# A change to a kernel

A Trainium2 kernel in raw Bass. Each change is traced through the code before it is run; then its result is given, and at the end why.

## The inputs

From the reference program:

~~~python
kernel_name = 'mk_xattn_ffn_d2_seqx_r8_1f17cd'
~~~

The reference program's inputs, by name, type and shape:

~~~text
x: float32 [8, 128, 512]
ctx_4096: float32 [8, 128, 512]
mask_1x1xSxS2_ff0: float32 [1, 1, 128, 128]
L0_xattn_Wq: float32 [512, 512]
L0_xattn_bq: float32 [512]
L0_xattn_Wk: float32 [512, 512]
L0_xattn_bk: float32 [512]
L0_ffn_W: float32 [512, 512]
L0_ffn_b: float32 [512]
L0_ffn_A: float32 [64, 512]
L0_ffn_B: float32 [512, 64]
L0_ffn_gate_w: float32 [4, 512]
L0_ffn_gate_b: float32 [4]
L1_xattn_q_proj_w: float32 [4096, 512]
L1_xattn_k_proj_w: float32 [1024, 512]
L1_xattn_v_proj_w: float32 [1024, 512]
L1_xattn_o_proj_w: float32 [512, 4096]
L1_xattn_q_norm_w: float32 [128]
L1_xattn_k_norm_w: float32 [128]
L1_ffn_gate_w: int32 [512, 1792]
L1_ffn_gate_z: int32 [4, 1792]
L1_ffn_gate_s: float32 [4, 1792]
L1_ffn_up_w: int32 [512, 1792]
L1_ffn_up_z: int32 [4, 1792]
L1_ffn_up_s: float32 [4, 1792]
L1_ffn_down_w: int32 [1792, 512]
L1_ffn_down_z: int32 [14, 512]
L1_ffn_down_s: float32 [14, 512]
~~~

## The kernel

This version passes the check below. Parts that the changes do not touch are left out, as marked.

~~~python
from contextlib import ExitStack
import concourse.bass as bass
from concourse import mybir
F32 = mybir.dt.float32
F32R = mybir.dt.float32r
I32 = mybir.dt.int32
ALU = mybir.AluOpType
ACT = mybir.ActivationFunctionType
AX_X = mybir.AxisListType.X
P = 128
T = 8
HALF = T // 2
D = 512
KT = D // P
TOK = T * P
NKV = 8
REP = 4
RANKS = (8, 16, 32, 64)
RMAX = RANKS[-1]
NR = len(RANKS)
F = 1792
UNITS = F // P
EPS = 1e-5
SCALE0 = 1.0 / float(D) ** 0.5
SCALE1 = 1.0 / float(P) ** 0.5
RING = 4
FIRST = 8
WQ0, WKEY, WFFN, WVAL = 12, 16, 24, 28
WGRP = 36
STEPS = NKV * T
DONE = T + STEPS
BODY = 2 * T
def cross_attention_ffn(nc, x, ctx, ctxT, wk0, wq0, bqk, wkey, wffn, wval, agT, bTb, gate_b, norm_w, mask,
                        wqo, ffn_w, ffn_z, up_s, gd_s, out):
    with ExitStack() as stack:
        def sb(name, shape, dt=F32):
            return stack.enter_context(nc.sbuf_tensor(name, shape, dt))
        def sem(name):
            return stack.enter_context(nc.semaphore(name))
# ... lines 40 to 44 left out
        raw = sb("raw", [P, RING, D])
        sq = sb("sq", [P, D])
        norm = sb("norm", [P, 2, D])
# ... lines 48 to 66 left out
        down_s = sb("down_s", [P, 2, KT])
# ... lines 68 to 80 left out
        QUART = KT * TOK
# ... lines 82 to 93 left out
        UW = 3 * D
        GATE, UP, DOWN = (slice(k * D, (k + 1) * D) for k in range(3))
        def unit_raw(par, which):
            a = par * (2 * UW + D) + which * UW
            return kv[:, a:a + (D if which == 2 else UW)]
        accT = kv[:, 2 * QUART:3 * QUART].rearrange("p (c n) -> p c n", c=KT)
        def unit_w(par, part):
            return split[:, par, part * D:(part + 1) * D]
        def unit_h(par, part):
            a = (2 * par + part) * TOK
            return split[:, 2:4, :].rearrange("p b n -> p (b n)")[:, a:a + TOK]
        def wbuf(b, part):
            return split[:, b, part * KT * D:(part + 1) * KT * D].rearrange("p (m n) -> p m n", m=KT)
        ctxT_hi = split[:, 2, :].rearrange("p (m n) -> p m n", m=KT)
        ctxT_lo = split[:, 3, :].rearrange("p (m n) -> p m n", m=KT)
        KQ_BANK = (0, 1, 2, 3, 6, 7)
        PV_BANK = (2, 3, 4, 5)
        WQ_BUF, WO_BUF = (1, 2), (0, 3)
# ... lines 112 to 127 left out
        def chunk_raw(c):
            if c < FIRST:
                return kv[:, 3 * QUART + c * D:3 * QUART + (c + 1) * D]
            return raw[:, c % RING, :]
        p0T = (headT, prob)
        def as32(ap):
            return ap.bitcast(F32)
        def heads(ap):
            return ap.rearrange("p (h n) -> p h n", h=REP)
        def over(col, n):
            return col.unsqueeze(2).to_broadcast([P, col.shape[1], n])
        def tile(t):
            return slice(t * P, (t + 1) * P)
        def ln_buf(k, t):
            return raw[:, t % RING, :] if k == 3 else (headT, score)[t % 2][:]
        def ln_bank(k, t):
            return bank[(4, 5, 0, 1, 4, 5, 7, 0)[t] if k == 3 else 4 + t % 2]
        LN_GROUPS = ((0, HALF), (HALF, T - 1), (T - 1, T))
        bank = [stack.enter_context(nc.psum_tensor(f"bank{i}", [P, D], F32)) for i in range(8)]
# ... lines 147 to 157 left out
        s_st = sem("ln_stats")
# ... lines 159 to 164 left out
        s_xlo = sem("ln_lo")
# ... lines 166 to 189 left out
        s_add = sem("resid_added")
# ... lines 191 to 213 left out
        s_f = sem("out_product")
        s_uw = [sem("unit_loaded0"), sem("unit_loaded1")]
        s_us = sem("unit_up_zero_sub")
        s_um = sem("unit_up_scaled")
        s_uh = sem("unit_up_hi")
        s_ul = sem("unit_up_lo")
        s_ug = sem("unit_gate_ready")
        s_ud = sem("unit_down_ready")
        s_gs = sem("gate_scales")
        s_ds = sem("down_scales")
        s_gp = sem("gate_product")
        s_g0 = sem("gate_scaled")
        s_ga = sem("gate_half_summed")
        s_gc = sem("gate_summed")
        s_u = sem("up_product")
        s_si = sem("silu")
        s_hm = sem("hidden")
        s_hh = sem("hidden_hi")
        s_hl = sem("hidden_lo")
        s_dn = sem("down_product")
        s_acc = sem("down_summed")
        s_ot = sem("sum_transposed")
        s_out = sem("stored")
        block = stack.enter_context(nc.Block())
        def lo_done(eng, c):
            if isinstance(c, int) and c < WQ0 and c % 3:
                eng.wait_ge(s_loc, c - c // 3)
            elif isinstance(c, int) and c < WQ0:
                eng.wait_ge(s_lo, c // 3 + 1)
            else:
                eng.wait_ge(s_lo, c - WQ0 + KT + 1)
        def at(p, k):
            return k if p is None else BODY * p + k
        def unit_at(p, k):
            return k if p is None else 2 * p + k
        gate1 = (headT, sq)
        @block.sync
        def _(sp):
            def load(c, src):
                if c >= FIRST + RING:
                    lo_done(sp, c - RING)
                sp.dma_start(chunk_raw(c), src).then_inc(s_first[c] if c < FIRST else s_raw[c % RING], 16)
            for k in range(KT):
                load(3 * k, wk0[k])
                for h in range(2):
                    load(3 * k + 1 + h, ctxT[k, :, h * D:(h + 1) * D])
                if k in (1, 2):
                    half = slice(HALF * (k - 1), HALF * k)
                    sp.dma_start(resid[:, half, :], x[half].rearrange("b p d -> p b d")).then_inc(s_x[k - 1], 16)
            for dst, src in ((bias, bqk), (nw, norm_w), (mask_sb, mask), (gb, gate_b.to_broadcast([P, NR])),
                             (gds, gd_s)):
                sp.dma_start(dst[:], src).then_inc(s_small, 16)
            for c in range(WQ0, WGRP):
                w, c0 = [(w, c0) for w, c0 in ((wq0, WQ0), (wkey, WKEY), (wffn, WFFN), (wval, WVAL))
                         if c >= c0][-1]
                load(c, w[c - c0])
                if c == WKEY - 1:
                    sp.dma_start(ctxn, ctx.rearrange("b p d -> p b d")).then_inc(s_ctxn, 16)
                if c == WFFN - 1:
                    sp.wait_ge(s_pv0, T)
                    sp.dma_start(ag_sb, agT).then_inc(s_lora, 16)
                    sp.dma_start(btb_sb, bTb).then_inc(s_lora, 16)
            for k in range(2 * KT):
                load(WGRP + k, wqo[k])
            def next_group_chunk(i, p):
                c = WGRP + T + i
                lo_done(sp, WGRP + T + at(p, i) - RING)
                sp.dma_start(raw[:, c % RING, :], wqo[T + i if p is None else BODY * p + (T + i)]).then_inc(s_raw[c % RING], 16)
            with sp.Fori(0, STEPS // BODY - 1) as p:
                for j in range(BODY):
                    next_group_chunk(j, p)
            for i in range(STEPS - BODY, STEPS - T):
                next_group_chunk(i, None)
            def load_unit(i, par):
                for which, src in ((0, ffn_w[i]), (1, ffn_z[bass.ds(i, 1), :].to_broadcast([P, UW])),
                                   (2, up_s[bass.ds(i, 1), :].to_broadcast([P, D]))):
                    dst = unit_raw(par, which)
                    sp.dma_start(dst if which == 2 else dst.bitcast(I32), src).then_inc(s_uw[par], 16)
            for par in range(2):
                sp.wait_ge(s_c, T * -(-(par + 1) * (2 * UW + D) // TOK))
                load_unit(par, par)
            with sp.Fori(0, UNITS // 2 - 1) as p:
                for u in range(2):
                    sp.wait_ge(s_ud, 2 * p + u + 1)
                    sp.wait_ge(s_ul, 2 * p + u + 1)
                    load_unit(2 * p + u + 2, u)
            for t in range(T):
                sp.wait_ge(s_add, DONE + t + 1)
                sp.dma_start(out[t], resid[:, t, :]).then_inc(s_out, 16)
            sp.wait_ge(s_out, 16 * T)
        @block.gpsimd
        def _(pool):
            pool.memset(ident[:], 0.0).then_inc(s_const, 1)
            pool.memset(mhalf[:], -0.5).then_inc(s_const, 1)
            pool.memset(eps[:], EPS).then_inc(s_const, 1)
            pool.wait_ge(s_const, 1)
            pool.affine_select(out=ident[:], in_=ident[:], compare_op=ALU.not_equal, fill=1.0, base=0,
                               pattern=[[-1, P]], channel_multiplier=1).then_inc(s_const, 1)
            pool.wait_ge(s_const, 4)
            def lo(c, n=None):
                pool.wait_ge(s_hi, (c if n is None else n) + 1)
                pool.tensor_tensor(chunk_dst(c, 1), chunk_raw(c), as32(chunk_dst(c, 0)),
                                   ALU.subtract).then_inc(s_lo, 1)
            def ln_rstd(k, h):
                n = 2 * k + h
                first, end = LN_GROUPS[h] if k == 3 else (HALF * h, HALF * (h + 1))
                cols, size = slice(first, end), end - first
                pool.wait_ge(s_ag, T * k + end)
                pool.tensor_tensor(veps[:, cols], mv[:, cols, 1], eps[:, 0:size], ALU.add).then_inc(s_ve, 1)
                pool.wait_ge(s_ve, n + 1)
                pool.tensor_tensor(rstd[:, cols], veps[:, cols], mhalf[:, 0:size], ALU.pow).then_inc(s_rstd, 1)
            def rms_of(par, n, s_in, s_mid, s_done):
                pool.wait_ge(s_in, n)
                pool.tensor_tensor(msq[:, par, :], ssq[:, par, :], eps[:, 0:REP], ALU.add).then_inc(s_mid, 1)
                pool.wait_ge(s_mid, n)
                pool.tensor_tensor(rms[:, par, :], msq[:, par, :], mhalf[:, 0:REP], ALU.pow).then_inc(s_done, 1)
            for k in range(2):
                lo(3 * k)
# ... lines 332 to 349 left out
            def up_scale(i, p):
                n, par = unit_at(p, i), i % 2
                pool.wait_ge(s_us, n + 1)
                pool.tensor_tensor(unit_raw(par, 0)[:, UP], unit_raw(par, 1)[:, UP], unit_raw(par, 2), ALU.mult)\
                    .then_inc(s_um, 1)
            def up_lo(i, p):
                n, par = unit_at(p, i), i % 2
                pool.wait_ge(s_uh, n + 1)
                pool.tensor_tensor(unit_w(par, 2), unit_raw(par, 0)[:, UP], as32(unit_w(par, 1)), ALU.subtract)\
                    .then_inc(s_ul, 1)
            def hidden_lo(i, p, h):
                n, par = unit_at(p, i), i % 2
                pool.wait_ge(s_hh, 2 * n + h + 1)
                pool.tensor_tensor(unit_h(par, 1)[:, h * D:(h + 1) * D], norm[:, h, :],
                                   as32(unit_h(par, 0)[:, h * D:(h + 1) * D]), ALU.subtract).then_inc(s_hl, 1)
            def gate_add(i, p, h):
                g = (score, prob)[h]
                pool.wait_ge(s_g0, 2 * (2 * unit_at(p, i) + h) + 2)
                pool.tensor_tensor(g[:], g[:], gate1[h][:], ALU.add).then_inc(s_ga, 1)
            def unit(i, p):
                more = p is not None or i < UNITS - 1
                gate_add(i, p, 0)
                if i >= 1:
                    hidden_lo(i - 1, p, 1)
                if more:
                    up_scale(i + 1, p)
                gate_add(i, p, 1)
                hidden_lo(i, p, 0)
                if more:
                    up_lo(i + 1, p)
            def step(j, p):
                if 0 <= j + 3 and (p is not None or j + 3 < STEPS):
                    i = j + 3
                    rms_of(0, at(p, i) + 1, s_sq, s_ms, s_rr)
                if 0 <= j + 2 and (p is not None or j + 2 < STEPS):
                    i = j + 2
                    pool.wait_ge(s_ri, at(p, i) + 1)
                    pool.tensor_tensor(heads(prob[:]), heads(prob[:]), over(rinv[:, 0:REP], P), ALU.mult)\
                        .then_inc(s_pn, 1)
                if j == -1:
                    for c in range(WGRP + KT, WGRP + 2 * KT):
                        lo(c)
                if j >= 0 and (p is not None or j < STEPS - T):
                    lo(WGRP + T + j, WGRP + T + at(p, j))
# ... lines 394 to 399 left out
                step(j, None)
                if j == STEPS - 7:
                    up_scale(0, None)
                if j == STEPS - 5:
                    up_lo(0, None)
                    up_scale(1, None)
                if j == STEPS - 3:
                    up_lo(1, None)
                if j == STEPS - 5:
                    ln_rstd(3, 0)
            ln_rstd(3, 1)
            ln_rstd(3, 2)
            for h in range(2):
                gate_add(0, None, h)
            hidden_lo(0, None, 0)
            unit(1, None)
            with pool.Fori(0, UNITS // 2 - 2) as p:
                for u in range(2):
                    unit(u + 2, p)
            for i in range(UNITS - 2, UNITS):
                unit(i, None)
            hidden_lo(UNITS - 1, None, 1)
        @block.scalar
        def _(act):
            def hi(c, p=None):
                turn = (c - FIRST) // RING if p is None else (c - FIRST) // RING + p * (BODY // RING)
                if c < FIRST:
                    act.wait_ge(s_first[c], 16)
                else:
                    act.wait_ge(s_raw[c % RING], 16 * (turn + 1))
                act.activation(chunk_dst(c, 0), chunk_raw(c), ACT.Copy).then_inc(s_hi, 1)
            def ln_hi(k, t, keep=False):
                n = T * k + t
                act.wait_ge(s_xt, n + 1)
                src = ln_bank(k, t)[:].rearrange("p (m n) -> p m n", m=KT)
                if keep:
                    act.activation(xnT32[:, :, tile(t)], src, ACT.Copy)
                act.activation(xnT_hi[:, :, tile(t)], src, ACT.Copy).then_inc(s_xhi, 1)
            for c in range(WQ0):
                hi(c)
            for t in range(2):
                ln_hi(0, t)
            hi(WQ0)
# ... lines 443 to 459 left out
            for b in range(T):
                act.wait_ge(s_nm0, b // HALF + 1)
                act.activation(p0[:, tile(b)], bank[4 + b // HALF][:, tile(b % HALF)], ACT.Exp,
                               bias=nmax[:, b:b + 1], scale=SCALE0, accum_out=rsum[:, b:b + 1]).then_inc(s_ex0, 1)
            for h in range(2):
                act.wait_ge(s_pt0, HALF * (h + 1))
                act.activation(p0T[h][:], bank[h][:], ACT.Copy).then_inc(s_pe0, 1)
            def squares(src, par, s_done):
                for h in range(REP):
                    done = act.activation(sq[:, tile(h)], src[:, tile(h)], ACT.Square, scale=float(P) ** -0.5,
                                          accum_out=ssq[:, par, h:h + 1])
                done.then_inc(s_done, 1)
            act.wait_ge(s_wqk, 1)
            for m in range(2 * T + 2):
# ... lines 474 to 482 left out
                if m >= 2:
# ... lines 484 to 486 left out
                    act.activation(keyT.rearrange("p (g n) -> p g n", g=NKV)[:, g0:g0 + REP, tile(n % T)],
                                   heads(bank[2 + n % 2][:]), ACT.Copy, scale=wqk[:, 0:1]).then_inc(s_ke, 1)
                if T + 1 <= m < T + 1 + KT:
                    hi(WFFN + m - (T + 1))
# ... lines 491 to 494 left out
            for h in range(2):
                act.wait_ge(s_ht, HALF * (h + 1))
                act.activation(hmT[0:RMAX, h * D:(h + 1) * D], bank[4 + h][0:RMAX, :], ACT.Copy).then_inc(s_he, 1)
            act.wait_ge(s_w, T)
            for c in range(WVAL + KT, WGRP):
                hi(c)
            def copy_values(m):
                act.wait_ge(s_v, m + 1)
                vb, t = divmod(m, T)
                act.activation(val[:, t * NKV * P + vb * D:t * NKV * P + (vb + 1) * D], bank[6 + m % 2][:],
                               ACT.Copy).then_inc(s_ve1, 1)
            for m in range(2 * T - 3):
                copy_values(m)
# ... lines 508 to 511 left out
            def step(j, p):
                def valid(k):
                    return 0 <= k and (p is not None or k < STEPS)
                if valid(j + 1):
                    i = j + 1
                    g = i // T if p is None else 2 * p + i // T
                    if i >= 1 or p is not None:
                        act.wait_ge(s_e, at(p, i))
                    act.activation(vcur_hi[:], val[:, bass.ds(g * P + (i % T) * NKV * P, P)], ACT.Copy)\
                        .then_inc(s_vh, 1)
                if valid(j + 2):
                    act.wait_ge(s_b, at(p, j + 2) + 1)
                    act.activation(headT[:], bank[1][:], ACT.Copy).then_inc(s_qt, 1)
                if valid(j + 3):
                    act.wait_ge(s_a, at(p, j + 3) + 1)
                    squares(bank[0], 0, s_sq)
                if valid(j + 1):
                    act.wait_ge(s_d, at(p, j + 1) + 1)
                    act.activation(probT_hi[:], bank[3][:], ACT.Copy).then_inc(s_pt, 1)
                if valid(j + 2):
                    i = j + 2
                    act.wait_ge(s_mx, at(p, i) + 1)
                    act.wait_ge(s_d, at(p, i))
                    for h in range(REP):
                        done = act.activation(prob[:, tile(h)], score[:, tile(h)], ACT.Exp, bias=nmax[:, h:h + 1],
                                              accum_out=rsum[:, h:h + 1])
                    done.then_inc(s_ex, 1)
                if j == -1:
                    copy_values(2 * T - 1)
                    for c in range(WGRP + KT, WGRP + 2 * KT):
                        hi(c)
                if j >= 0 and (p is not None or j < STEPS - T):
                    if j % T == KT:
                        act.wait_ge(s_f, at(p, j - KT) + 1)
                    hi(WGRP + T + j, p)
                if p is None and j == STEPS - 2:
                    for t in range(HALF):
                        ln_hi(3, t)
                if valid(j + 1):
                    act.wait_ge(s_e, at(p, j + 1) + 1)
                    act.activation(aoT_hi[:], bank[6][:], ACT.Copy).then_inc(s_ah, 1)
            def up_hi(i, p):
                n, par = unit_at(p, i), i % 2
                act.wait_ge(s_um, n + 1)
                if i >= 2:
                    act.wait_ge(s_u, 2 * (n - 1))
                act.activation(unit_w(par, 1), unit_raw(par, 0)[:, UP], ACT.Copy).then_inc(s_uh, 1)
            for j in range(-3, 0):
                step(j, None)
# ... lines 561 to 574 left out
            def gate_scale(i, p, h):
                n, par = unit_at(p, i), i % 2
                if h == 0:
                    act.wait_ge(s_gs, n + 1)
                for k in range(2):
                    act.wait_ge(s_gp, KT * (2 * n + h) + k + 1)
                    if i >= 1 and k == 0:
                        act.wait_ge(s_hm, 2 * (n - 1) + h + 1)
                    if i >= 1 and k == 1:
                        act.wait_ge(s_ga, 2 * (n - 1) + h + 1)
                    act.activation((score, prob)[h][:] if k == 0 else gate1[h][:], bank[k][:], ACT.Copy,
                                   scale=gate_s[:, par, k:k + 1]).then_inc(s_g0, 1)
            def silu(i, p, h):
                n = unit_at(p, i)
                act.wait_ge(s_gc, 2 * (2 * n + h + 1))
                act.activation((score, prob)[h][:], (score, prob)[h][:], ACT.Silu).then_inc(s_si, 1)
            def gate_scales(i, p):
                act.activation(gate_s[:, i % 2, :], gds[:, bass.ds(unit_at(p, i), 1), 0:KT], ACT.Copy)\
                    .then_inc(s_gs, 1)
            def down_scales(i, p):
                act.activation(down_s[:, i % 2, :], gds[:, bass.ds(unit_at(p, i), 1), KT:2 * KT], ACT.Copy)\
                    .then_inc(s_ds, 1)
            def hidden_hi(i, p, h):
                n, par = unit_at(p, i), i % 2
                act.wait_ge(s_hm, 2 * n + h + 1)
                if i >= 2:
                    act.wait_ge(s_dn, T * (n - 2) + HALF * (h + 1))
                act.activation(unit_h(par, 0)[:, h * D:(h + 1) * D], norm[:, h, :], ACT.Copy).then_inc(s_hh, 1)
            def unit(i, p):
                gate_scale(i, p, 0)
                if i >= 1:
                    hidden_hi(i - 1, p, 1)
                silu(i, p, 0)
                down_scales(i, p)
                if p is not None or i < UNITS - 1:
                    gate_scales(i + 1, p)
                gate_scale(i, p, 1)
                hidden_hi(i, p, 0)
                if p is not None or i < UNITS - 1:
                    up_hi(i + 1, p)
                silu(i, p, 1)
            gate_scales(0, None)
            gate_scale(0, None, 0)
            for t in range(HALF, T):
                ln_hi(3, t)
            silu(0, None, 0)
            down_scales(0, None)
            gate_scales(1, None)
            gate_scale(0, None, 1)
            hidden_hi(0, None, 0)
            silu(0, None, 1)
            unit(1, None)
            with act.Fori(0, UNITS // 2 - 2) as p:
                for u in range(2):
                    unit(u + 2, p)
            for i in range(UNITS - 2, UNITS):
                unit(i, None)
            hidden_hi(UNITS - 1, None, 1)
        @block.vector
        def _(dve):
            def ln_tile_stats(t):
                dve.bn_stats(st[:, t, :], resid[:, t, :]).then_inc(s_st, 1)
            def ln_stats(k, h, first=None, end=None, done=0):
                first, end = HALF * h if first is None else first, HALF * (h + 1) if end is None else end
                for t in range(first + done, end):
                    ln_tile_stats(t)
                for t in range(first, end):
                    dve.wait_ge(s_st, T * k + t + 1)
                    dve.bn_aggr(mv[:, t, :], st[:, t, :]).then_inc(s_ag, 1)
            def ln_norm(k, t):
                n = T * k + t
                group = [h for h, (first, _) in enumerate(LN_GROUPS) if t >= first][-1] if k == 3 else t // HALF
                dve.wait_ge(s_rstd, 2 * k + group + 1)
                ring = RING if k == 3 else 2
                if n >= ring and not (k == 3 and t < ring):
                    dve.wait_ge(s_xt, n - ring + 1)
                dve.tensor_scalar(ln_buf(k, t), resid[:, t, :], mv[:, t, 0:1], rstd[:, t:t + 1],
                                  ALU.subtract, ALU.mult).then_inc(s_xn, 1)
            def ln_lo(k, t):
                n = T * k + t
                dve.wait_ge(s_xhi, n + 1)
                dve.tensor_tensor(xnT_lo[:, :, tile(t)], ln_bank(k, t)[:].rearrange("p (m n) -> p m n", m=KT),
                                  as32(xnT_hi[:, :, tile(t)]), ALU.subtract).then_inc(s_xlo, 1)
            def ctx_lo(c):
                dve.wait_ge(s_hi, c + 1)
                dve.tensor_tensor(chunk_dst(c, 1), chunk_raw(c), as32(chunk_dst(c, 0)), ALU.subtract)\
                    .then_inc(s_loc, 1)
# ... lines 662 to 670 left out
            dve.wait_ge(s_small, 80)
            dve.tensor_tensor(wqk[:], nw[:, 0:1], nw[:, 1:2], ALU.mult).then_inc(s_wqk, 1)
            for t in range(T):
                ln_lo(0, t)
                if t + 2 < T:
                    ln_norm(0, t + 2)
            for h in range(2):
                cols = slice(HALF * h, HALF * (h + 1))
                dve.wait_ge(s_sc0, HALF * (h + 1))
                dve.tensor_reduce(rinv[:, cols], heads(bank[4 + h][:]), AX_X, ALU.max).then_inc(s_mx0, 1)
                dve.wait_ge(s_mx0, h + 1)
                dve.tensor_scalar(nmax[:, cols], rinv[:, cols], -SCALE0, None, ALU.mult).then_inc(s_nm0, 1)
            dve.wait_ge(s_nm0, 2)
            for h in range(2):
# ... lines 685 to 687 left out
            def key_norm(n):
                dve.wait_ge(s_kr, n + 1)
                if n == 0:
                    dve.wait_ge(s_pt0, T)
                if n >= 2:
                    dve.wait_ge(s_kt, n - 1)
                dve.tensor_tensor(heads(norm[:, n % 2, :]), heads(bank[6 + n % 2][:]), over(rms[:, n % 2, :], P),
                                  ALU.mult).then_inc(s_kn, 1)
            for b in range(T):
                if b % HALF == 0:
# ... lines 698 to 700 left out
                dve.scalar_tensor_tensor(out=resid[:, b, :], in0=bank[PV_BANK[b % 4]][:], scalar=rinv[:, b:b + 1],
                                         in1=resid[:, b, :], op0=ALU.mult, op1=ALU.add).then_inc(s_at0, 1)
                if b == HALF - 1:
                    dve.wait_ge(s_at0, b + 1)
# ... lines 705 to 717 left out
            for h in range(2):
# ... lines 719 to 722 left out
                dve.tensor_tensor(sc[:, cols, :], src[:, :, RMAX:RMAX + NR],
                                  gb[:].unsqueeze(1).to_broadcast([P, HALF, NR]), ALU.add).then_inc(s_rt, 1)
            dve.wait_ge(s_rt, 2)
            dve.tensor_copy(pmax[:, :, 0], sc[:, :, 0]).then_inc(s_rt, 1)
            for r in range(1, NR):
                dve.wait_ge(s_rt, 2 + r)
                dve.tensor_tensor(pmax[:, :, r], pmax[:, :, r - 1], sc[:, :, r], ALU.max).then_inc(s_rt, 1)
            dve.wait_ge(s_rt, 2 + NR)
            dve.tensor_tensor(ind[:], pmax[:, :, 0:NR - 1],
# ... lines 732 to 738 left out
            for t in range(T):
                dve.wait_ge(s_w, t + 1)
                dve.tensor_tensor(resid[:, t, :], bank[t % 4][:], resid[:, t, :], ALU.add).then_inc(s_add, 1)
                if t % HALF == HALF - 1:
                    dve.wait_ge(s_add, t + 1)
                    ln_stats(2, t // HALF)
            for t in range(T + 1):
# ... lines 746 to 749 left out
            def add_out(j, p):
                dve.wait_ge(s_f, at(p, j) + 1)
                dve.tensor_tensor(resid[:, j % T, :], bank[7][:], resid[:, j % T, :], ALU.add).then_inc(s_add, 1)
            def step(j, p):
                def valid(k):
                    return 0 <= k and (p is not None or k < STEPS)
                if valid(j + 1):
                    i = j + 1
                    g = i // T if p is None else 2 * p + i // T
                    dve.wait_ge(s_vh, at(p, i) + 1)
                    dve.tensor_tensor(vcur_lo[:], val[:, bass.ds(g * P + (i % T) * NKV * P, P)], as32(vcur_hi[:]),
                                      ALU.subtract).then_inc(s_vl, 1)
                if valid(j + 2):
                    i = j + 2
                    dve.wait_ge(s_c, at(p, i) + 1)
                    dve.wait_ge(s_ex, at(p, i))
                    dve.scalar_tensor_tensor(out=heads(score[:]), in0=heads(bank[2][:]), scalar=SCALE1,
                                             in1=mask_sb[:].unsqueeze(1).to_broadcast([P, REP, P]),
                                             op0=ALU.mult, op1=ALU.add).then_inc(s_sm, 1)
                    dve.wait_ge(s_sm, at(p, i) + 1)
                    dve.tensor_reduce(nmax[:, 0:REP], heads(score[:]), AX_X, ALU.max, negate=True)\
                        .then_inc(s_mx, 1)
                if valid(j + 1):
                    dve.wait_ge(s_pt, at(p, j + 1) + 1)
                    dve.tensor_tensor(probT_lo[:], bank[3][:], as32(probT_hi[:]), ALU.subtract).then_inc(s_ptl, 1)
                if valid(j + 3):
                    i = j + 3
                    dve.wait_ge(s_rr, at(p, i) + 1)
                    dve.tensor_tensor(heads(norm[:, 0, :]), heads(bank[0][:]), over(rms[:, 0, :], P), ALU.mult)\
                        .then_inc(s_qn, 1)
                if valid(j + 2):
                    dve.wait_ge(s_ex, at(p, j + 2) + 1)
                    dve.reciprocal(rinv[:, 0:REP], rsum[:, 0:REP]).then_inc(s_ri, 1)
                if p is None and j == STEPS - 4:
                    lo_done(dve, WGRP + STEPS - 1)
                    for t in range(HALF):
                        ln_norm(3, t)
                if p is None and j == STEPS - 2:
                    for t in range(HALF):
                        ln_lo(3, t)
                if p is None and j == STEPS - 3:
                    dve.wait_ge(s_add, T + STEPS - 3)
                    ln_tile_stats(HALF)
                if valid(j) and (p is not None or j < STEPS - 1):
                    add_out(j, p)
                if p is None and j == STEPS - 3:
                    dve.wait_ge(s_add, T + STEPS - 2)
                    ln_tile_stats(HALF + 1)
                if valid(j + 1):
                    dve.wait_ge(s_ah, at(p, j + 1) + 1)
                    dve.tensor_tensor(aoT_lo[:], bank[6][:], as32(aoT_hi[:]), ALU.subtract).then_inc(s_al, 1)
            for j in range(-3, 0):
                step(j, None)
            with dve.Fori(0, STEPS // BODY - 1) as p:
                for j in range(BODY):
                    step(j, p)
            def sub_up(i, p):
                n, par = unit_at(p, i), i % 2
                turn = n // 2 if p is None else p + i // 2
                dve.wait_ge(s_uw[par], 48 * (turn + 1))
                zero = unit_raw(par, 1)[:, UP]
                dve.tensor_tensor(zero, unit_raw(par, 0)[:, UP].bitcast(I32), zero.bitcast(I32), ALU.subtract)\
                    .then_inc(s_us, 1)
            def sub(par, cols, part, done):
                dve.tensor_tensor(unit_w(par, part), unit_raw(par, 0)[:, cols].bitcast(I32),
                                  unit_raw(par, 1)[:, cols].bitcast(I32), ALU.subtract).then_inc(done, 1)
            def sub_gate(i, p):
                if i >= 2:
                    dve.wait_ge(s_gp, 2 * KT * (unit_at(p, i) - 1))
                sub(i % 2, GATE, 0, s_ug)
            def sub_down(i, p):
                if i >= 2:
                    dve.wait_ge(s_dn, T * (unit_at(p, i) - 1))
                sub(i % 2, DOWN, 3, s_ud)
            for j in range(STEPS - BODY, STEPS):
# ... lines 825 to 833 left out
                if j == STEPS - HALF - 1:
                    dve.wait_ge(s_add, T + j + 1)
                    ln_stats(3, 0)
            def gate_sum(i, p, h, k):
                n, par = unit_at(p, i), i % 2
                g = (score, prob)[h]
                dve.wait_ge(s_gp, KT * (2 * n + h) + k + 1)
                if k == 2:
                    dve.wait_ge(s_ga, 2 * n + h + 1)
                else:
                    dve.wait_ge(s_gc, 2 * (2 * n + h) + 1)
                dve.scalar_tensor_tensor(out=g[:], in0=bank[k][:], scalar=gate_s[:, par, k:k + 1], in1=g[:],
                                         op0=ALU.mult, op1=ALU.add).then_inc(s_gc, 1)
            def hidden_up(i, p, h):
                n = unit_at(p, i)
                dve.wait_ge(s_si, 2 * n + h + 1)
                dve.wait_ge(s_u, 2 * n + h + 1)
                if i >= 1:
                    dve.wait_ge(s_hl, 2 * (n - 1) + h + 1)
                dve.tensor_tensor(norm[:, h, :], (score, prob)[h][:], bank[6 + h][:], ALU.mult).then_inc(s_hm, 1)
            def add_down(i, p, h, c):
                if i < 0:
                    return
                n, dst, scale = unit_at(p, i), accT[:, c, h * D:(h + 1) * D], down_s[:, i % 2, c:c + 1]
                if h == 0 and c == 0:
                    dve.wait_ge(s_ds, n + 1)
                dve.wait_ge(s_dn, T * n + HALF * h + c + 1)
                if i == 0 and p is None:
                    dve.tensor_scalar(dst, bank[4 + c % 2][:], scale, None, ALU.mult).then_inc(s_acc, 1)
                else:
                    dve.scalar_tensor_tensor(out=dst, in0=bank[4 + c % 2][:], scalar=scale, in1=dst,
                                             op0=ALU.mult, op1=ALU.add).then_inc(s_acc, 1)
            def unit(i, p):
                sub_down(i, p)
                more = p is not None or i < UNITS - 1
                for h in range(2):
                    add_down(i - 1, p, h, 0)
                    gate_sum(i, p, h, 2)
                    gate_sum(i, p, h, 3)
                    add_down(i - 1, p, h, 1)
                    if h == 0 and more:
                        sub_up(i + 1, p)
                    hidden_up(i, p, h)
                    add_down(i - 1, p, h, 2)
                    add_down(i - 1, p, h, 3)
                    if h == 0 and more:
                        sub_gate(i + 1, p)
            dve.wait_ge(s_add, T + STEPS - 1)
            ln_stats(3, 1, end=T - 1, done=2)
            add_out(STEPS - 1, None)
            dve.wait_ge(s_add, T + STEPS)
            ln_stats(3, 1, first=T - 1)
            for t in range(HALF, T):
                ln_norm(3, t)
            ln_lo(3, HALF)
            for t in range(HALF + 1, T):
                ln_lo(3, t)
                if t == HALF + 1:
                    gate_sum(0, None, 0, 2)
            gate_sum(0, None, 0, 3)
            hidden_up(0, None, 0)
            for k in range(2, KT):
                gate_sum(0, None, 1, k)
            hidden_up(0, None, 1)
            unit(1, None)
            with dve.Fori(0, UNITS // 2 - 2) as p:
                for u in range(2):
                    unit(u + 2, p)
            for i in range(UNITS - 2, UNITS):
                unit(i, None)
            for h in range(2):
                for c in range(KT):
                    add_down(UNITS - 1, None, h, c)
            for t in range(T):
                dve.wait_ge(s_ot, t + 1)
                dve.tensor_tensor(resid[:, t, :], bank[t % 4][:], resid[:, t, :], ALU.add).then_inc(s_add, 1)
        @block.tensor
        def _(pe):
            def three(dst, l_hi, l_lo, r_hi, r_lo, first, last):
                pe.matmul(dst, l_hi, r_hi, start=first, stop=False)
                pe.matmul(dst, l_hi, r_lo, start=False, stop=False)
                return pe.matmul(dst, l_lo, r_hi, start=False, stop=last)
            def ln_transpose(k, t):
                n = T * k + t
                pe.wait_ge(s_xn, n + 1)
                if k == 3 and t == T - 2:
                    pe.wait_ge(s_add, T + STEPS)
                elif k == 3 and t == T - 1:
                    pe.wait_ge(s_g0, 1)
                elif k == 3 and t >= HALF:
                    pe.wait_ge(s_xlo, n - 3)
                elif n >= 2 and not (k == 3 and t < HALF):
                    pe.wait_ge(s_xlo, n - 1)
                for m in range(KT):
                    done = pe.transpose(ln_bank(k, t)[:, tile(m)], ln_buf(k, t)[:, tile(m)], ident[:])
                done.then_inc(s_xt, 1)
            pe.wait_ge(s_const, 4)
            def kq0(n, k):
                m, h = (n % (2 * KT)) // 2, n % 2
                is_q = n // (2 * KT)
                r_hi, r_lo = ((ctxT_hi, ctxT_lo), (xnT_hi, xnT_lo))[is_q]
                done = three(bank[KQ_BANK[n % 6]][:], wbuf(is_q, 0)[:, k, tile(m)], wbuf(is_q, 1)[:, k, tile(m)],
                             r_hi[:, k, h * D:(h + 1) * D], r_lo[:, k, h * D:(h + 1) * D], k == 0, k == KT - 1)
                if k == KT - 1:
                    done.then_inc(s_kq, 1)
# ... lines 939 to 960 left out
            def keys(m):
                kb, t = divmod(m, T)
                if t == 0:
                    lo_done(pe, WKEY + KT * (kb + 1) - 1)
                if m >= 2:
                    pe.wait_ge(s_kn, m - 1)
                for k in range(KT):
                    done = three(bank[6 + m % 2][:], ctxT_hi[:, k, tile(t)], ctxT_lo[:, k, tile(t)],
                                 wbuf(kb, 0)[:, k, :], wbuf(kb, 1)[:, k, :], k == 0, k == KT - 1)
                done.then_inc(s_ka, 1)
            keys(0)
            p0 = norm[:].rearrange("p a n -> p (a n)")
            for b in range(T):
                pe.wait_ge(s_ex0, b + 1)
                pe.transpose(bank[b // HALF][:, tile(b % HALF)], p0[:, tile(b)], ident[:]).then_inc(s_pt0, 1)
            keys(1)
            pe.wait_ge(s_ctxn, 16)
# ... lines 978 to 983 left out
            def dense(t):
                for k in range(KT):
                    three(bank[t % 4][:], xnT_hi[:, k, tile(t)], xnT_lo[:, k, tile(t)],
                          wbuf(0, 0)[:, k, :], wbuf(0, 1)[:, k, :], k == 0, False)
# ... lines 988 to 1014 left out
            def routed(t):
                pe.matmul(bank[t % 4][:], hmT[:, tile(t)], btb_sb, start=False, stop=True).then_inc(s_w, 1)
            pe.wait_ge(s_ke, 2 * T)
            for t in range(2, HALF):
                dense(t)
            pe.wait_ge(s_rt, 3 + NR + NR - 1)
            for t in range(T):
                pe.transpose(bank[4 + t // HALF][0:RMAX, tile(t % HALF)], hs[:, t, :], ident[:]).then_inc(s_ht, 1)
            pe.wait_ge(s_he, 1)
            pe.wait_ge(s_one, 1)
# ... lines 1025 to 1027 left out
            for t in range(HALF, T):
                pe.wait_ge(s_add, t - HALF + 1)
                dense(t)
                routed(t)
            def values(m):
                vb, t = divmod(m, T)
                if t == 0:
                    lo_done(pe, WVAL + KT * (vb + 1) - 1)
                if m >= 2:
                    pe.wait_ge(s_ve1, m - 1)
                for k in range(KT):
                    done = three(bank[6 + m % 2][:], ctxT_hi[:, k, tile(t)], ctxT_lo[:, k, tile(t)],
                                 wbuf(1 - vb, 0)[:, k, :], wbuf(1 - vb, 1)[:, k, :], k == 0, k == KT - 1)
                done.then_inc(s_v, 1)
# ... lines 1042 to 1045 left out
            pe.wait_ge(s_xlo, 3 * T)
            pe.wait_ge(s_add, T)
            def gate(i, p, h):
                n, par = unit_at(p, i), i % 2
                if h == 0:
                    pe.wait_ge(s_ug, n + 1)
                if i == 0:
                    pe.wait_ge(s_xlo, 3 * T + HALF * (h + 1))
                for k in range(KT):
                    if i >= 1 or h == 1:
                        if k < 2:
                            pe.wait_ge(s_g0, 2 * (2 * n + h - 1) + k + 1)
                        else:
                            pe.wait_ge(s_gc, 2 * (2 * n + h - 1) + k - 1)
                    w = unit_w(par, 0)[:, tile(k)]
                    pe.matmul(bank[k][:], w, xnT_hi[:, k, h * D:(h + 1) * D], start=True, stop=False)
                    pe.matmul(bank[k][:], w, xnT_lo[:, k, h * D:(h + 1) * D], start=False, stop=True)\
                        .then_inc(s_gp, 1)
            def up(i, p, h, tiles=range(KT)):
                n, par = unit_at(p, i), i % 2
                if h == 0 and 0 in tiles:
                    pe.wait_ge(s_ul, n + 1)
                if i >= 1:
                    pe.wait_ge(s_hm, 2 * (n - 1) + h + 1)
                for k in tiles:
                    done = three(bank[6 + h][:], unit_w(par, 1)[:, tile(k)], unit_w(par, 2)[:, tile(k)],
                                 xnT_hi[:, k, h * D:(h + 1) * D], xnT_lo[:, k, h * D:(h + 1) * D],
                                 k == 0, k == KT - 1)
                if KT - 1 in tiles:
                    done.then_inc(s_u, 1)
            def down(i, p, h, columns):
                if i < 0:
                    return
                n, par = unit_at(p, i), i % 2
                for c in columns:
                    if c == 0:
                        if h == 0:
                            pe.wait_ge(s_ud, n + 1)
                        pe.wait_ge(s_hl, 2 * n + h + 1)
                    if i >= 1 or 2 * h + c >= 2:
                        pe.wait_ge(s_acc, T * n + HALF * h + c - 1)
                    w = unit_w(par, 3)[:, tile(c)]
                    pe.matmul(bank[4 + c % 2][:], w, unit_h(par, 0)[:, h * D:(h + 1) * D], start=True, stop=False)
                    pe.matmul(bank[4 + c % 2][:], w, unit_h(par, 1)[:, h * D:(h + 1) * D], start=False, stop=True)\
                        .then_inc(s_dn, 1)
            def step(j, p):
                def valid(k):
                    return 0 <= k and (p is not None or k < STEPS)
                if valid(j + 2):
                    n = at(p, j + 2)
                    pe.wait_ge(s_qn, n + 1)
                    pe.wait_ge(s_qt, n)
                    for h in range(REP):
                        done = pe.transpose(bank[1][:, tile(h)], norm[:, 0, tile(h)], ident[:])
                    done.then_inc(s_b, 1)
                if p is None and j == STEPS - 3:
                    for t in range(2):
                        ln_transpose(3, t)
                if p is None and j == STEPS - 2:
                    for t in range(2, HALF):
                        ln_transpose(3, t)
                if p is None and j == STEPS - 1:
# ... lines 1108 to 1136 left out
                if valid(j):
# ... lines 1138 to 1142 left out
                    pe.wait_ge(s_al, n + 1)
                    pe.wait_ge(s_add, T + n)
                    b = WO_BUF[j // T % 2]
                    for h in range(REP):
# ... lines 1147 to 1153 left out
                    n = at(p, j + 1)
                    pe.wait_ge(s_ptl, n + 1)
                    if j >= 0:
                        pe.wait_ge(s_al, n)
                    three(bank[6][:], vcur_hi[:], vcur_lo[:], probT_hi[:], probT_lo[:], True, True)\
                        .then_inc(s_e, 1)
            for j in range(-3, 0):
                step(j, None)
                if j < -1:
                    values(2 * T + j)
            with pe.Fori(0, STEPS // BODY - 1) as p:
                for j in range(BODY):
                    step(j, p)
            def unit(i, p):
                for h in range(2):
                    gate(i, p, h)
                    down(i - 1, p, h, (0, 1))
                    up(i, p, h)
                    down(i - 1, p, h, (2, 3))
            for j in range(STEPS - BODY, STEPS):
                step(j, None)
            up(0, None, 0, (0, 1))
            for t in range(HALF, T):
                ln_transpose(3, t)
            up(0, None, 0, (2, 3))
            gate(0, None, 1)
            up(0, None, 1)
            unit(1, None)
            with pe.Fori(0, UNITS // 2 - 2) as p:
                for u in range(2):
                    unit(u + 2, p)
            for i in range(UNITS - 2, UNITS):
                unit(i, None)
            for h in range(2):
                down(UNITS - 1, None, h, range(KT))
            for t in range(T):
                pe.wait_ge(s_acc, T * (UNITS - 1) + HALF * (t // HALF + 1))
                if t >= 4:
                    pe.wait_ge(s_add, DONE + t - 3)
                for c in range(KT):
                    done = pe.transpose(bank[t % 4][:, tile(c)], accT[:, c, tile(t)], ident[:])
                done.then_inc(s_ot, 1)
def _program(nc, shapes):
    args = {n: nc.dram_tensor(f"in_{n}_dram", s, d, kind="ExternalInput").ap() for n, s, d in shapes}
    args["out"] = nc.dram_tensor("out_0_dram", (T, P, D), F32, kind="ExternalOutput").ap()
    cross_attention_ffn(nc, **args)
def kernel(**inputs):
    import numpy as np
    import concourse.bacc as bacc
    from concourse.bass_utils import run_bass_kernel_spmd
    a = {k: np.asarray(v) for k, v in inputs.items()}
    def rows(w):
        return w.T
    def blocks(w, n):
        return w.reshape(-1, P, w.shape[1] // n, n).transpose(2, 0, 1, 3)
    def units(w):
        return w.reshape(KT, P, UNITS, P).transpose(2, 1, 0, 3).reshape(UNITS, P, D)
    def unit_rows(w):
        return w.reshape(KT, UNITS, P).transpose(1, 0, 2).reshape(UNITS, D)
# ... lines 1213 to 1244 left out
~~~

## The check

Each version is built for the chip and then run in the instruction-level simulator with its race detector on. The run must end, and the outputs must be finite and agree with the reference within bounds. A version can fail by a data race, a semaphore race, a deadlock, NaN or inf, wrong values, a read of memory that it has not written, or a refusal by the build. The simulator fills memory that was never written with NaN and refuses most reads of bytes that still belong to an earlier tile.

## Change 1, to the kernel above

~~~diff
--- before.py
+++ after.py
@@ -232,6 +232,9 @@
         s_hl = sem("hidden_lo")
         s_dn = sem("down_product")
         s_acc = sem("down_summed")
+        s_hll = sem("last_hidden_lo")
+        s_dsc = sem("last_down_scaled")
+        s_dga = sem("last_down_summed_by_gpsimd")
         s_ot = sem("sum_transposed")
         s_out = sem("stored")
         block = stack.enter_context(nc.Block())
@@ -246,6 +249,7 @@
             return k if p is None else BODY * p + k
         def unit_at(p, k):
             return k if p is None else 2 * p + k
+        POOL_DOWN = ((0, 1), (0, 3), (1, 1))
         gate1 = (headT, sq)
         @block.sync
         def _(sp):
@@ -418,7 +422,11 @@
                     unit(u + 2, p)
             for i in range(UNITS - 2, UNITS):
                 unit(i, None)
-            hidden_lo(UNITS - 1, None, 1)
+            for e, (h, c) in enumerate(POOL_DOWN):
+                dst = accT[:, c, h * D:(h + 1) * D]
+                pool.wait_ge(s_dsc, e + 1)
+                pool.wait_ge(s_acc, T * (UNITS - 2) + HALF * h + c + 1)
+                pool.tensor_tensor(dst, dst, raw[:, e, :], ALU.add).then_inc(s_dga, 1)
         @block.scalar
         def _(act):
             def hi(c, p=None):
@@ -630,6 +638,10 @@
             for i in range(UNITS - 2, UNITS):
                 unit(i, None)
             hidden_hi(UNITS - 1, None, 1)
+            for e, (h, c) in enumerate(POOL_DOWN):
+                act.wait_ge(s_dn, T * (UNITS - 1) + HALF * h + c + 1)
+                act.activation(raw[:, e, :], bank[4 + c][:], ACT.Copy,
+                               scale=down_s[:, (UNITS - 1) % 2, c:c + 1]).then_inc(s_dsc, 1)
         @block.vector
         def _(dve):
             def ln_tile_stats(t):
@@ -792,9 +804,6 @@
                     ln_tile_stats(HALF)
                 if valid(j) and (p is not None or j < STEPS - 1):
                     add_out(j, p)
-                if p is None and j == STEPS - 3:
-                    dve.wait_ge(s_add, T + STEPS - 2)
-                    ln_tile_stats(HALF + 1)
                 if valid(j + 1):
                     dve.wait_ge(s_ah, at(p, j + 1) + 1)
                     dve.tensor_tensor(aoT_lo[:], bank[6][:], as32(aoT_hi[:]), ALU.subtract).then_inc(s_al, 1)
@@ -855,13 +864,14 @@
                 if i < 0:
                     return
                 n, dst, scale = unit_at(p, i), accT[:, c, h * D:(h + 1) * D], down_s[:, i % 2, c:c + 1]
+                src = bank[4 + (c if p is None and i == UNITS - 1 else c % 2)][:]
                 if h == 0 and c == 0:
                     dve.wait_ge(s_ds, n + 1)
                 dve.wait_ge(s_dn, T * n + HALF * h + c + 1)
                 if i == 0 and p is None:
-                    dve.tensor_scalar(dst, bank[4 + c % 2][:], scale, None, ALU.mult).then_inc(s_acc, 1)
+                    dve.tensor_scalar(dst, src, scale, None, ALU.mult).then_inc(s_acc, 1)
                 else:
-                    dve.scalar_tensor_tensor(out=dst, in0=bank[4 + c % 2][:], scalar=scale, in1=dst,
+                    dve.scalar_tensor_tensor(out=dst, in0=src, scalar=scale, in1=dst,
                                              op0=ALU.mult, op1=ALU.add).then_inc(s_acc, 1)
             def unit(i, p):
                 sub_down(i, p)
@@ -879,17 +889,18 @@
                     if h == 0 and more:
                         sub_gate(i + 1, p)
             dve.wait_ge(s_add, T + STEPS - 1)
-            ln_stats(3, 1, end=T - 1, done=2)
+            ln_stats(3, 1, end=T - 1, done=1)
+            for t in range(HALF, T - 1):
+                ln_norm(3, t)
             add_out(STEPS - 1, None)
             dve.wait_ge(s_add, T + STEPS)
             ln_stats(3, 1, first=T - 1)
-            for t in range(HALF, T):
-                ln_norm(3, t)
             ln_lo(3, HALF)
-            for t in range(HALF + 1, T):
+            ln_lo(3, HALF + 1)
+            ln_norm(3, T - 1)
+            gate_sum(0, None, 0, 2)
+            for t in range(HALF + 2, T):
                 ln_lo(3, t)
-                if t == HALF + 1:
-                    gate_sum(0, None, 0, 2)
             gate_sum(0, None, 0, 3)
             hidden_up(0, None, 0)
             for k in range(2, KT):
@@ -901,9 +912,14 @@
                     unit(u + 2, p)
             for i in range(UNITS - 2, UNITS):
                 unit(i, None)
+            dve.wait_ge(s_hh, 2 * UNITS)
+            last = (UNITS - 1) % 2
+            dve.tensor_tensor(unit_h(last, 1)[:, D:2 * D], norm[:, 1, :], as32(unit_h(last, 0)[:, D:2 * D]),
+                              ALU.subtract).then_inc(s_hll, 1)
             for h in range(2):
                 for c in range(KT):
-                    add_down(UNITS - 1, None, h, c)
+                    if (h, c) not in POOL_DOWN:
+                        add_down(UNITS - 1, None, h, c)
             for t in range(T):
                 dve.wait_ge(s_ot, t + 1)
                 dve.tensor_tensor(resid[:, t, :], bank[t % 4][:], resid[:, t, :], ALU.add).then_inc(s_add, 1)
@@ -1172,10 +1188,12 @@
                     down(i - 1, p, h, (2, 3))
             for j in range(STEPS - BODY, STEPS):
                 step(j, None)
-            up(0, None, 0, (0, 1))
-            for t in range(HALF, T):
+            for t in range(HALF, T - 2):
                 ln_transpose(3, t)
-            up(0, None, 0, (2, 3))
+            up(0, None, 0, range(KT - 1))
+            for t in range(T - 2, T):
+                ln_transpose(3, t)
+            up(0, None, 0, (KT - 1,))
             gate(0, None, 1)
             up(0, None, 1)
             unit(1, None)
@@ -1184,10 +1202,34 @@
                     unit(u + 2, p)
             for i in range(UNITS - 2, UNITS):
                 unit(i, None)
+            pe.wait_ge(s_ud, UNITS)
+            last = (UNITS - 1) % 2
+            taken = {0: 0, 1: 0}
             for h in range(2):
-                down(UNITS - 1, None, h, range(KT))
+                if h == 0:
+                    pe.wait_ge(s_hl, 2 * UNITS - 1)
+                else:
+                    pe.wait_ge(s_hll, 1)
+                for c in range(KT):
+                    if h == 1:
+                        taken[(0, c) in POOL_DOWN] += 1
+                        if (0, c) in POOL_DOWN:
+                            pe.wait_ge(s_dsc, taken[1])
+                        else:
+                            pe.wait_ge(s_acc, T * (UNITS - 1) + taken[0])
+                    elif c < 2:
+                        pe.wait_ge(s_acc, T * (UNITS - 1) - 1 + c)
+                    else:
+                        pe.wait_ge(s_hm, 2 * UNITS - 3 + c)
+                    w = unit_w(last, 3)[:, tile(c)]
+                    for part in range(2):
+                        done = pe.matmul(bank[4 + c][:], w, unit_h(last, part)[:, h * D:(h + 1) * D],
+                                         start=(part == 0), stop=(part == 1))
+                    done.then_inc(s_dn, 1)
             for t in range(T):
-                pe.wait_ge(s_acc, T * (UNITS - 1) + HALF * (t // HALF + 1))
+                by_pool = sum(h <= t // HALF for h, _ in POOL_DOWN)
+                pe.wait_ge(s_acc, T * (UNITS - 1) + HALF * (t // HALF + 1) - by_pool)
+                pe.wait_ge(s_dga, by_pool)
                 if t >= 4:
                     pe.wait_ge(s_add, DONE + t - 3)
                 for c in range(KT):
~~~

### Trace

1. The diff, in order.
 - Three semaphores are added: s_hll, s_dsc, s_dga.
 - POOL_DOWN = ((0,1),(0,3),(1,1)) is added.
 - GpSimd tail: hidden_lo(13,·,1) becomes three adds of raw[:, e] into accT.
 - Scalar tail: three scaled copies, bank[4+c] to raw[:, e].
 - Vector step: ln_tile_stats(5) and its s_add wait are removed.
 - add_down: source is bank[4+c] for unit 13.
 - Vector LN tail: done=1, norms 4..6 before add_out(63), norm 7 after lo 5, gate_sum moved.
 - Vector tail: the last hidden low part, with POOL_DOWN skipped.
 - PE: up(0,·,0) is split 3+1 around transposes 4,5 and 6,7.
 - PE tail: the last down uses banks 4..7, and the final waits are recounted.

2. LN statistics. s_st is counted in tile order: 0..3 in ln_stats(3,0) at j=59, tile 4 at j=61, then `ln_stats(3, 1, end=T - 1, done=1)` issues tiles 5 and 6. The bn_aggr waits are 29, 30, 31, which match. Is resid tile 5 final? `dve.wait_ge(s_add, T + STEPS - 1)` = 71 covers add_out(62), hence add_out(61), which wrote tile 5. The removed wait of 70 is subsumed. s_ag reaches 31, and later 32 from tile 7.

3. Could the earlier norms deadlock? ln_norm(3,4..6) waits s_rstd 8, s_xt 25, 26, 27. s_rstd 8 is GpSimd's ln_rstd(3,1), which waits s_ag 31, already issued. Its earlier printed work at j=59..61 (up_scale, up_lo) needs s_us and s_uh, neither tied to add_out(63) in printed code. The Scalar lines that place up_hi are left out. s_xt 25..27 come from transposes 0..2, issued by PE at steps 61 and 62. PE step 63 waits s_add 71, already reached. So add_out(63) may sit behind the norms without a cycle. raw[0..2] is overwritten only after those s_xt values, so the old readers are done. mv read on Vector is ordered through s_ag and s_rstd.

4. PE transposes. Tile 4: s_xn 29, s_xlo 25, bank 4. Tile 5: s_xn 30, s_xlo 26, bank 5. Both old contents have been read, because ln_lo itself followed s_xhi. Then up tiles 0,1,2 go into bank 6: the s_ul 1 wait fires because 0 is in the range, and step 63 waited s_al 64, which clears bank 6. Tile 6: s_xn 31 and s_add 72, so bank 7 has been consumed by add_out(63). Tile 7: s_xn 32 and s_g0 1, so the Scalar copy from bank 0 is done. `(KT - 1,)` has no 0 and ends the group with stop and s_u. The interleaved transposes go to banks 7 and 0, so first_mm there does not clear bank 6's bits.

5. Does moving norm 7 after ln_lo 4 and 5 form a ring? ln_lo(3,4) needs s_xhi 29, from Scalar after gate_scale(0,·,0), which needs s_gp 1 and 2. The call that places gate(0,·,0) is in unprinted lines, but PE goes on to tiles 4 and 5 without needing norm 7. Scalar then takes tiles 4, 5, 6, 7 in turn. Vector finishes lo 5, then norm 7: s_rstd 9 from s_ag 32 (already issued) and s_xt 28. gate_sum(0,·,0,2) waits s_gp 3 and s_ga 1; GpSimd's gate_add(0) follows ln_rstd(3,2) and needs s_g0 2. Nothing there needs tiles 6 or 7. lo 6 and 7 then get their transposes. gate(0,·,1) waits s_xlo 32, so bank 0 is not overwritten while tile 7 is being read. No ring closes.

6. Last hidden low part. GpSimd's unit(13) leaves s_hl at 27, and PE asks 2*14-1 = 27 for h=0. Vector waits s_hh 28, subtracts from norm[:,1] into unit_h(1,1)[D:2D], and increments s_hll to 1. Are the old bytes still in use by unit 11's down? hidden_hi(13,·,1) waited s_dn 88+8 = 96, so they are free. norm[:,1] is Vector's own write, but s_hh 28 follows s_hm 28. No wait on s_hl 28 remains.

7. PE down 13, h=0.
 - c=0 waits s_acc 103, unit 12's h=1 c=2 read of bank 4; c=1 waits 104, bank 5.
 - c=2 waits s_hm 27, bank 6 read by hidden_up(13,0); c=3 waits s_hm 28, bank 7.
 Those increments come from Vector's unit(13), which of PE's work needs nothing later than PE's unit(13). For unit 13, hidden_up(·,1) asks s_hl 26, given by hidden_lo(12,1), which is kept.

8. h=1 by hand.
 - c=0: taken[0]=1, s_acc 105, Vector has read bank 4.
 - c=1: (0,1) is in the set, s_dsc 1, Scalar has read bank 5.
 - c=2: s_acc 106, bank 6. c=3: s_dsc 2, bank 7.
 Boolean keys match 0 and 1. s_dn rises 105..112 in (h,c) order, and Scalar waits 106, 108, 110, matching (0,1), (0,3), (1,1). Each bank passes from one reader to PE behind a wait, so no shared-bank overlap exists.

9. Is the Scalar read of down_s[:,1] behind its own write unguarded? There is no s_ds wait on Scalar. The write precedes hidden_hi(13,·,0) on that strict FIFO. That one's s_hh 27 is waited by GpSimd, whose s_hl 27 is waited by PE, whose s_dn 106 is waited by Scalar. The path closes by completion semaphores, provided a later increment on Scalar covers the earlier write. `squares` signals only its last of four writes on the same ground, and the Trainium skill states the Scalar queue is strict FIFO.

10. raw[:, 0..2] as scratch: last readers were PE's transposes 4..6, far before s_dn 106. unit_raw lives in kv, not raw. GpSimd reads each slot after s_dsc e+1, and no slot is reused. The operands are legal: Scalar reads PSUM with a [P,1] scale, and GpSimd touches SBUF only.

11. GpSimd adds into accT after s_acc 98, 100, 102. Vector's unit 12 order h,c gives (0,1)=98, (0,3)=100, (1,1)=102: exact. Vector no longer touches those three blocks. It adds (0,0), (0,2), (1,0), (1,2), (1,3), so s_acc ends at 109.

12. Final waits: t<4 gives by_pool 2, s_acc 106, s_dga 2; t≥4 gives 3, 109, 3. Both cover every c of the needed half. Reused banks 0..3 had their readers finish before the Vector increments. Each new semaphore has one incrementing engine, and s_add still ends at DONE+8.

13. Weighing: every count agrees and no ring closes. The riskiest access is Scalar's down_s read with no direct wait, closed by `act.wait_ge(s_dn, T * (UNITS - 1) + HALF * h + c + 1)` behind PE's `pe.wait_ge(s_hl, 2 * UNITS - 1)`. Arithmetic changes at most by a rounding of the scaled product. The remaining doubt is the unprinted step lines. The forecast is a pass.

Verdict before the run: it passes the check (chance of passing: 88 in 100).

### Result

The version passed the check.

## Why change 1 passed

A near version failed with a semaphore race:

~~~text
SemaphoreRace: DVE (I-3976) increments semaphore 197:hidden_lo from 27 to 28 and is not ordered after PE (I-7454)'s wait for it >= 27, which can be met by Pool (I-1013) (incremented it to 27) and also by this update: on hardware the wait may pass after either.
~~~

From that version to this one (the hunks that bear on the fault; 4 others are left out):

~~~diff
--- before.py
+++ after.py
@@ -233,4 +233,5 @@
         s_dn = sem("down_product")
         s_acc = sem("down_summed")
+        s_hll = sem("last_hidden_lo")
         s_dsc = sem("last_down_scaled")
         s_dga = sem("last_down_summed_by_gpsimd")
@@ -914,5 +916,5 @@
             last = (UNITS - 1) % 2
             dve.tensor_tensor(unit_h(last, 1)[:, D:2 * D], norm[:, 1, :], as32(unit_h(last, 0)[:, D:2 * D]),
-                              ALU.subtract).then_inc(s_hl, 1)
+                              ALU.subtract).then_inc(s_hll, 1)
             for h in range(2):
                 for c in range(KT):
@@ -1208,6 +1203,28 @@
             for i in range(UNITS - 2, UNITS):
                 unit(i, None)
+            pe.wait_ge(s_ud, UNITS)
+            last = (UNITS - 1) % 2
+            taken = {0: 0, 1: 0}
             for h in range(2):
-                down(UNITS - 1, None, h, range(KT))
+                if h == 0:
+                    pe.wait_ge(s_hl, 2 * UNITS - 1)
+                else:
+                    pe.wait_ge(s_hll, 1)
+                for c in range(KT):
+                    if h == 1:
+                        taken[(0, c) in POOL_DOWN] += 1
+                        if (0, c) in POOL_DOWN:
+                            pe.wait_ge(s_dsc, taken[1])
+                        else:
+                            pe.wait_ge(s_acc, T * (UNITS - 1) + taken[0])
+                    elif c < 2:
+                        pe.wait_ge(s_acc, T * (UNITS - 1) - 1 + c)
+                    else:
+                        pe.wait_ge(s_hm, 2 * UNITS - 3 + c)
+                    w = unit_w(last, 3)[:, tile(c)]
+                    for part in range(2):
+                        done = pe.matmul(bank[4 + c][:], w, unit_h(last, part)[:, h * D:(h + 1) * D],
+                                         start=(part == 0), stop=(part == 1))
+                    done.then_inc(s_dn, 1)
             for t in range(T):
                 by_pool = sum(h <= t // HALF for h, _ in POOL_DOWN)
~~~

The version passed. The easiest place to break was the last unit's split hidden low part: Pool makes half 0, `hidden_lo(i, p, 0)`, and Vector makes half 1. PE reads half 0 after `pe.wait_ge(s_hl, 2 * UNITS - 1)`, which is 27.

In this version only Pool increments `s_hl`: 26 times for units 0 to 12, once for unit 13. Reaching 27 can only mean that half 0 is written. Vector signals `.then_inc(s_hll, 1)`, and PE reads half 1 after `pe.wait_ge(s_hll, 1)`.

The near version ended the same subtract in `.then_inc(s_hl, 1)`. The message names exactly that: DVE's 27 to 28 is unordered with PE's wait for 27, which Pool's increment or DVE's can meet. Vector waits for `s_hh` 28, which comes from Scalar and does not wait for Pool's subtract. DVE could therefore supply the 27th increment while half 0's low part is unwritten.

The deciding rule, from the message, is that a wait must not be satisfiable by a different, unordered increment. The other rewritten waits also recount: banks 4 and 5 wait for `s_acc` 103 and 104, banks 6 and 7 for `s_hm` 27 and 28, and the final waits are `s_acc` 106 then 109 with `s_dga` 2 then 3. What the near version would compute on a chip was not run.

The trace in hindsight. The forecast was right. Steps 6 and 12 decided it: `s_hl` stops at 27, "No wait on s_hl 28 remains", and "Each new semaphore has one incrementing engine". Neither step asked what would happen if Vector raised `s_hl`, which is the near version's fault; step 13 ranked the `down_s` read as riskiest instead. Steps 3 and 5 rested partly on left-out lines, the placement of `up_hi` and of `gate(0,·,0)`; the pass settles for the simulator that no deadlock arises there, and that the `down_s` read in step 9 is accepted.

To carry over. When one half of a producer's work moves to another engine, check whether both engines would increment the semaphore that a consumer waits on; unless the increment that a wait does not count is ordered after that wait or after the increments that it counts, give the moved half its own semaphore and wait.
